# A change to a kernel

A Trainium2 kernel in Tile for eight cores. Each change is traced through the code before it is run; then its result is given, and at the end why.

## The inputs

From the reference program:

~~~python
kernel_name = 'mk_conv_preact_d2_conv_nchw128_fa776f'
_drawn_inputs = setup_float32
def setup_float32(seed: int = 0):
    np.random.seed(seed)
    _w = jnp.asarray
    def _rec_inputs():
        import jax
        import jax.numpy as jnp
        _gk = jax.random.key(0)
        x = -0.0003929 + 0.9999 * jax.random.normal(jax.random.fold_in(_gk, 1), (8, 128, 128, 128), jnp.float32)
        return x
    x = _rec_inputs()
    def _L0_conv_setup():
        import jax, jax.numpy as jnp
        import numpy as np
        HEADS = 4
        DIM_HEAD = 32
        DIM = 128
        HIDDEN = HEADS * DIM_HEAD
        key = jax.random.key(0)
        k1, k2, k3, k4 = jax.random.split(key, 4)
        B, C, H, W = (8, DIM, 128, 128)
        x = jax.random.normal(k1, (B, C, H, W), dtype=jnp.float32)
        w_qkv = jax.random.normal(k2, (3 * HIDDEN, DIM), dtype=jnp.float32) * (1.0 / np.sqrt(DIM))
        w_out = jax.random.normal(k3, (DIM, HIDDEN), dtype=jnp.float32) * (1.0 / np.sqrt(HIDDEN))
        b_out = jax.random.normal(k4, (DIM,), dtype=jnp.float32) * 0.01
        return {'x': x, 'w_qkv': w_qkv, 'w_out': w_out, 'b_out': b_out}
    _L0_conv_all = _L0_conv_setup()
    _L0_conv_in = {k: v for k, v in _L0_conv_all.items() if k in ('w_qkv', 'w_out', 'b_out', )}
    del _L0_conv_all
    def _L1_conv_setup():
        import jax, jax.numpy as jnp
        import numpy as np
        K = 3
        OUT = 128
        PAD = K // 2
        key = jax.random.key(0)
        k1, k2 = jax.random.split(key)
        x = jax.random.normal(k1, (32, 128, 56, 56), dtype=jnp.float32)
        weight = jax.random.normal(k2, (K * K * OUT, 128), dtype=jnp.float32) * 0.05
        return {'x': x, 'weight': weight}
    _L1_conv_all = _L1_conv_setup()
    _L1_conv_in = {k: v for k, v in _L1_conv_all.items() if k in ('weight', )}
    del _L1_conv_all
    return {
        "x": x,
        "L0_conv_w_qkv": _L0_conv_in["w_qkv"],
        "L0_conv_w_out": _L0_conv_in["w_out"],
        "L0_conv_b_out": _L0_conv_in["b_out"],
        "L1_conv_weight": _L1_conv_in["weight"],
    }
def setup_float32(seed=0):
    import zlib
    import numpy as np
    out = dict(_drawn_inputs(seed))
    spreads = {}
    factors = {'L0_conv_b_out': 6.295}
    for name, (base, spread) in spreads.items():
        noise = np.random.default_rng([zlib.crc32(name.encode()), seed]).standard_normal(out[name].shape)
        drawn = base * np.exp(spread * noise) if base else spread * noise
        out[name] = jnp.asarray(drawn.astype(out[name].dtype))
    for name, factor in factors.items():
        out[name] = (out[name] * factor).astype(out[name].dtype)
    return out
def setup_inputs():
    return {k: jnp.asarray(v).astype(jnp.bfloat16) for k, v in setup_float32(0).items()}
~~~

## The kernel

This version passes the check below.

~~~python
import numpy as np
import concourse.bass as bass
import concourse.tile as tile
from contextlib import ExitStack
from concourse import mybir
from concourse.libnrt import ArmIdentity
from concourse.kernels.custom_comms.operand import get_peer_info
F32 = mybir.dt.float32
BF = mybir.dt.bfloat16
I32 = mybir.dt.int32
ALU = mybir.AluOpType
ACTF = mybir.ActivationFunctionType
ENG = mybir.EngineType
G = 4
NR = G
R = 128 // G
PX = R * 128
CR = 8
NC = R // CR
CPX = CR * 128
NSLOT = 4
HW = 16384
def input_shard_spec():
    return {}
def _core_of_rank(arm, r):
    want = arm.logical - arm.logical % 8 + r
    base = int(arm) - int(arm) % 8
    for k in range(base, base + 8):
        a = ArmIdentity(k, n=128)
        if a.logical == want:
            return a
    raise AssertionError("no such core")
def kernel(tc, ins, outs):
    nc = tc.nc
    out = outs[0]
    x_in = ins["x"]
    wqkv, wout = ins["L0_conv_w_qkv"], ins["L0_conv_w_out"]
    bout, wconv = ins["L0_conv_b_out"], ins["L1_conv_weight"]
    eye = np.eye(128, dtype=np.float32)
    ga = np.kron(np.eye(32, dtype=np.float32), np.full((4, 4), 0.25, np.float32))
    msk = np.kron(np.eye(4, dtype=np.float32), np.ones((32, 32), np.float32))
    consts = nc.inline_tensor(np.concatenate([eye, ga, msk], 1), name="consts_k")
    import ml_dtypes
    eye_d = nc.inline_tensor(eye.astype(ml_dtypes.bfloat16), name="eye_k")
    edge = np.ones((8, 128, 4), np.float32)
    for r in range(8):
        edge[r, :, 0] = 0.0 if r % G == 0 else 1.0
        edge[r, :, 1] = 0.0 if r % G == G - 1 else 1.0
    edge[:, :, 2:4] = edge[:, :, 0:2] - 1.0
    edges = nc.inline_tensor(edge, name="edges_k")
    pid = nc.partition_id()
    h = pid % G
    grp = pid // G
    es = ExitStack()
    with es:
        cst = es.enter_context(tc.sbuf_pool(name="cst", bufs=1))
        big = es.enter_context(tc.sbuf_pool(name="big", bufs=1))
        sm = es.enter_context(tc.sbuf_pool(name="sm", bufs=2))
        ps = es.enter_context(tc.psum_pool(name="ps", bufs=1))
        xs = []
        def new_x():
            xs.append(big.tile([128, R + 2, 128], BF, name="x", bufs=4))
        for k in range(NR):
            new_x()
        def load_x(k, parts):
            n = R // parts
            for j in range(parts):
                nc.sync.dma_start(out=xs[k][:, 1 + j * n:1 + (j + 1) * n, :],
                                  in_=x_in[bass.ds(grp * NR + k, 1), :, bass.ds(h * R + j * n, n), :].rearrange("b c h w -> c (b h) w"))
        def load_halo(k):
            for (row, dst) in (((h * R + 127) % 128, 0), ((h * R + R) % 128, R + 1)):
                nc.sync.dma_start(out=xs[k][:, dst, :],
                                  in_=x_in[bass.ds(grp * NR + k, 1), :, bass.ds(row, 1), :].rearrange("b c h w -> c (b h w)"))
        warm = cst.tile([128, 512], BF, name="warm")
        nc.vector.memset(warm[:], 0.0)
        wact = cst.tile([128, 1], F32, name="wact")
        eyeb = cst.tile([128, 128], BF, name="eyeb")
        nc.scalar.dma_start(out=eyeb[:], in_=eye_d[:, :])
        nc.scalar.activation(out=wact[:], in_=warm[:, 0:1], func=ACTF.Exp)
        load_x(0, 4)
        wq_l = cst.tile([128, 3, 128], BF, name="wq_l")
        nc.sync.dma_start(out=wq_l[:], in_=wqkv[:, :].rearrange("(t d) c -> d t c", t=3))
        ct = cst.tile([128, 384], F32, name="ct")
        nc.sync.dma_start(out=ct[:], in_=consts[:, :])
        wo_l = cst.tile([128, 128], BF, name="wo_l")
        nc.sync.dma_start(out=wo_l[:], in_=wout[:, :])
        bo = cst.tile([128, 1], BF, name="bo")
        nc.sync.dma_start(out=bo[:], in_=bout[:].rearrange("(c o) -> c o", o=1))
        ed = cst.tile([128, 4], F32, name="ed")
        nc.sync.dma_start(out=ed[:], in_=edges[bass.ds(pid, 1), :, :].rearrange("a p f -> p (a f)"))
        load_halo(0)
        load_x(1, 4)
        wc_l = cst.tile([128, 9, 128], BF, name="wc_l")
        def load_rest():
            nc.vector.memset(wc_l[:, 0, 0:1], 0.0)
            nc.vector.memset(xs[2][:, 1, 0:1], 0.0)
            nc.sync.dma_start(out=wc_l[:], in_=wconv[:, :].rearrange("(t o) i -> o t i", t=9))
            load_x(2, 4)
            load_halo(1)
            load_halo(2)
            load_x(3, 4)
            load_halo(3)
        eyef, gaf, mskf = ct[:, 0:128], ct[:, 128:256], ct[:, 256:384]
        onesf = cst.tile([128, 128], F32, name="onesf")
        nc.vector.memset(onesf[:], 1.0)
        xTs = []
        for i in range(2):
            xt = big.tile([128, R, 130], BF, name=f"xT{i}")
            nc.vector.memset(xt[:, :, 128:130], 1.0)
            xTs.append(xt)
        xTs = [xTs[k % 2] for k in range(NR)]
        wkT = cst.tile([128, 128], BF, name="wkT")
        wvT = cst.tile([128, 128], BF, name="wvT")
        woT = cst.tile([128, 128], BF, name="woT")
        wcT = cst.tile([128, 9, 128], BF, name="wcT")
        bof = cst.tile([128, 1], F32, name="bof")
        cU = cst.tile([128, 3, 384], BF, name="cU")
        eyen = cst.tile([128, 128], BF, name="eyen")
        nc.gpsimd.tensor_scalar(out=eyen[:], in0=eyeb[:], scalar1=-1.0, scalar2=None, op0=ALU.mult)
        ex1 = [big.tile([128, G, 130], F32, name=f"exa{k}") for k in range(2)] * 2
        ex2 = [big.tile([128, G, 130], F32, name=f"exb{k}") for k in range(2)] * 2
        land = [big.tile([128, 7, CPX], BF, name=f"land{s}") for s in range(NSLOT)]
        def weights_early():
            wt_ps = ps.tile([128, 8, 128], BF, name="wt_ps", tag="wk", bufs=3)
            nc.tensor.transpose(wt_ps[:, 0], wq_l[:, 1], eyeb[:])
            nc.vector.tensor_copy(out=wkT[:], in_=wt_ps[:, 0])
        def weights_mid():
            wt_ps = ps.tile([128, 8, 128], BF, name="wt_ps2", tag="wk", bufs=3)
            nc.tensor.transpose(wt_ps[:, 1], wq_l[:, 2], eyeb[:])
            nc.tensor.transpose(wt_ps[:, 2], wo_l[:], eyeb[:])
            nc.vector.tensor_copy(out=wvT[:], in_=wt_ps[:, 1])
            nc.vector.tensor_copy(out=woT[:], in_=wt_ps[:, 2])
            nc.vector.tensor_copy(out=bof[:], in_=bo[:])
        def weights_late(q):
            ctp = ps.tile([128, 8, 128], BF, name="ctp", tag="wk", bufs=3)
            for t in range(3):
                nc.tensor.transpose(ctp[:, t], wc_l[:, q * 3 + t], eyeb[:])
            nc.vector.tensor_copy(out=wcT[:, q * 3:(q + 1) * 3], in_=ctp[:, 0:3])
        def weights_planes():
            g = [wcT[:, q * 3:(q + 1) * 3].rearrange("p t o -> p (t o)") for q in range(3)]
            t02 = cst.tile([128, 384], F32, name="t02")
            nc.gpsimd.tensor_add(out=t02[:], in0=g[0], in1=g[2])
            nc.gpsimd.tensor_add(out=cU[:, 1], in0=t02[:], in1=g[1])
            nc.gpsimd.tensor_sub(out=cU[:, 2], in0=t02[:], in1=g[1])
        st = [dict() for _ in range(NR)]
        NP = R // 2
        def halo(k):
            nc.vector.tensor_scalar(out=xs[k][:, 0, :], in0=xs[k][:, 0, :], scalar1=ed[:, 0:1], scalar2=None, op0=ALU.mult)
            nc.vector.tensor_scalar(out=xs[k][:, R + 1, :], in0=xs[k][:, R + 1, :], scalar1=ed[:, 1:2], scalar2=None, op0=ALU.mult)
        def new_v(k):
            st[k]["v"] = big.tile([128, 4, NP, 128], BF, name="v", bufs=2)
        def plane(k, j, half, eng):
            x, v = xs[k], st[k]["v"]
            i0, n = half * (NP // 2), NP // 2
            def d(q):
                return x[:, 2 * i0 + q:2 * i0 + q + 2 * n - 1:2, :]
            a, b, op = ((0, 2, ALU.subtract), (1, 2, ALU.add), (2, 1, ALU.subtract), (1, 3, ALU.subtract))[j]
            eng.tensor_tensor(out=v[:, j, i0:i0 + n, :], in0=d(a), in1=d(b), op=op)
        def rsqrt16(v, tag):
            y0 = sm.tile([128, 1], F32, name="y0" + tag)
            u = [sm.tile([128, 1], F32, name=f"u{i}" + tag) for i in range(2)]
            w = [sm.tile([128, 1], F32, name=f"w{i}" + tag) for i in range(2)]
            def seed():
                nc.vector.tensor_scalar(out=y0[:].bitcast(I32), in0=v[:].bitcast(I32), scalar1=-0.5, scalar2=float(0x5f3759df),
                                        op0=ALU.mult, op1=ALU.add)
            def step(i):
                y = (y0, w[0])[i]
                nc.vector.scalar_tensor_tensor(out=u[i][:], in0=y[:], scalar=v[:], in1=y[:], op0=ALU.mult, op1=ALU.mult)
                nc.vector.scalar_tensor_tensor(out=w[i][:], in0=u[i][:], scalar=(-3.0, -12.0)[i], in1=y[:],
                                               op0=ALU.add, op1=ALU.mult)
            return [seed, lambda: step(0), lambda: step(1), w[1]]
        def stage1(k, on_act=(1, 3)):
            s = st[k]
            xT = xTs[k]
            ng = R // 8
            tps = {}
            def evac(g, b0, b1, act):
                src, dst = tps[g][:, b0:b1], xT[:, g * 8 + b0:g * 8 + b1, 0:128]
                if act:
                    nc.scalar.copy(out=dst, in_=src)
                else:
                    nc.vector.tensor_copy(out=dst, in_=src)
            def t_(g, half):
                x = xs[k]
                if half == 0:
                    tps[g] = ps.tile([128, 8, 128], BF, name="tp", tag="wk", bufs=3)
                for b in range(half * 4, half * 4 + 4):
                    nc.tensor.transpose(tps[g][:, b], x[:, 1 + g * 8 + b, :], eyeb[:])
                if half == 1:
                    evac(g, 0, 8, g in on_act)
            def m_(g, half):
                if g == 0 and half == 0:
                    s["gram"] = ps.tile([128, 512], F32, name="gram", tag="acc", bufs=1)
                for b in range(half * 4, half * 4 + 4):
                    blk = g * 8 + b
                    nc.tensor.matmul(s["gram"][:, 0:129], lhsT=xT[:, blk, 0:128], rhs=xT[:, blk, 0:129],
                                     start=(blk == 0), stop=(blk == R - 1))
                if g == ng - 1 and half == 1:
                    (nc.scalar.copy if k > 1 else nc.vector.tensor_copy)(out=ex1[k][:, 0, 0:129], in_=s["gram"][:, 0:129])
            order = [(t_, 0), (t_, 1)]
            for g in range(2, ng):
                order += [(t_, g), (m_, g - 2)]
            order += [(m_, ng - 2), (m_, ng - 1)]
            return [(lambda f=f, g=g, hf=hf: f(g, hf)) for f, g in order for hf in (0, 1)]
        def stats(k):
            s = st[k]
            def a_():
                gt = sm.tile([128, 129], F32, name="gt")
                nc.vector.tensor_reduce(out=gt[:], in_=ex1[k][:, :, 0:129].rearrange("p g f -> p f g"),
                                        axis=mybir.AxisListType.X, op=ALU.add)
                mE = sm.tile([128, 2], F32, name="mE")
                nc.vector.tensor_scalar(out=mE[:, 0:1], in0=gt[:, 128:129], scalar1=1.0 / HW, scalar2=None, op0=ALU.mult)
                junk = sm.tile([128, 128], F32, name="junk", tag="junk", bufs=1)
                nc.vector.tensor_tensor_reduce(out=junk[:], in0=gt[:, 0:128], in1=eyef, scale=1.0 / HW, scalar=1e-5,
                                               op0=ALU.mult, op1=ALU.add, accum_out=mE[:, 1:2])
                s.update(gt=gt, mE=mE)
            def b0():
                g1p = ps.tile([128, 512], F32, name="g1p", tag="ms", bufs=1)
                nc.tensor.matmul(g1p[:, 0:2], lhsT=gaf, rhs=s["mE"][:], start=True, stop=True)
                g1 = sm.tile([128, 2], F32, name="g1")
                nc.vector.tensor_copy(out=g1[:], in_=g1p[:, 0:2])
                ve = sm.tile([128, 1], F32, name="ve")
                nc.vector.scalar_tensor_tensor(out=ve[:], in0=g1[:, 0:1], scalar=g1[:, 0:1], in1=g1[:, 1:2],
                                               op0=ALU.mult, op1=ALU.subtract, reverse1=True)
                s.update(g1=g1, newton=rsqrt16(ve, "a"))
            def b3():
                y = s["newton"][-1]
                wkTs = sm.tile([128, 128], BF, name="wkTs")
                nc.vector.tensor_scalar(out=wkTs[:], in0=wkT[:], scalar1=y[:], scalar2=0.0625, op0=ALU.mult, op1=ALU.mult)
                r1 = sm.tile([128, 1], F32, name="r1")
                nc.vector.tensor_scalar(out=r1[:], in0=y[:], scalar1=0.0625, scalar2=None, op0=ALU.mult)
                s.update(r1=r1, wkTs=wkTs)
            def nw(i):
                s["newton"][i]()
            return [a_, b0, lambda: nw(0), lambda: nw(1), lambda: (nw(2), b3())]
        def stats_late(k):
            s = st[k]
            def a_():
                mE, g1, r1 = s["mE"], s["g1"], s["r1"]
                dg = sm.tile([128, 3, 128], F32, name="dg", bufs=1)
                for i, v in enumerate((mE[:, 0:1], g1[:, 0:1], r1[:])):
                    nc.scalar.activation(out=dg[:, i], in_=eyef, func=ACTF.Identity, scale=v)
                s["dg"] = dg
            def b_():
                mE, g1, r1, gt, dg = s["mE"], s["g1"], s["r1"], s["gt"], s["dg"]
                bcp = ps.tile([128, 384], F32, name="bcp", tag="wk", bufs=3)
                nc.tensor.matmul(bcp[:], lhsT=onesf[:], rhs=dg[:].rearrange("p a b -> p (a b)"), start=True, stop=True)
                bc = sm.tile([128, 384], F32, name="bc")
                nc.scalar.copy(out=bc[:], in_=bcp[:])
                g1bc = bc[:, 128:256]
                wqs = sm.tile([128, 128], BF, name="wqs")
                nc.vector.tensor_tensor(out=wqs[:], in0=wq_l[:, 0], in1=bc[:, 256:384], op=ALU.mult)
                covx = sm.tile([128, 130], F32, name="covx")
                junk2 = sm.tile([128, 128], F32, name="junk2", bufs=1)
                nc.vector.tensor_scalar(out=junk2[:], in0=bc[:, 0:128], scalar1=mE[:, 0:1], scalar2=None, op0=ALU.mult)
                nc.vector.scalar_tensor_tensor(out=covx[:, 0:128], in0=gt[:, 0:128], scalar=1.0 / HW, in1=junk2[:],
                                               op0=ALU.mult, op1=ALU.subtract)
                nc.vector.tensor_sub(out=covx[:, 128:129], in0=mE[:, 0:1], in1=g1[:, 0:1])
                nc.vector.tensor_copy(out=covx[:, 129:130], in_=g1[:, 0:1])
                gb = sm.tile([128, 1], F32, name="gb")
                nc.vector.tensor_add(out=gb[:], in0=g1[:, 0:1], in1=bof[:])
                s.update(g1bc=g1bc, wqs=wqs, covx=covx, gb=gb)
            return [a_, b_]
        def stage2(k):
            s = st[k]
            x, xT = xs[k], xTs[k]
            ng = R // 4
            eTs = {}
            def k_(g):
                wkTs = s["wkTs"]
                kp = ps.tile([128, 4, 128], F32, name="kp", tag="wk", bufs=3)
                for b in range(4):
                    nc.tensor.matmul(kp[:, b], lhsT=x[:, 1 + g * 4 + b, :], rhs=wkTs[:], start=True, stop=True)
                eTs[g] = big.tile([128, 4, 128], BF, name="eT", bufs=4)
                nc.scalar.activation(out=eTs[g][:], in_=kp[:], func=ACTF.Exp)
            def a_(g):
                if g == 0:
                    s["pacc"] = ps.tile([128, 512], F32, name="pacc", tag="acc", bufs=1)
                for b in range(4):
                    blk = g * 4 + b
                    nc.tensor.matmul(s["pacc"][:, 0:129], lhsT=eTs[g][:, b], rhs=xT[:, blk, 0:129],
                                     start=(blk == 0), stop=(blk == R - 1))
                if g == ng - 1:
                    (nc.scalar.copy if k > 1 else nc.vector.tensor_copy)(out=ex2[k][:, 0, 0:129], in_=s["pacc"][:, 0:129])
            order = [(k_, 0), (k_, 1), (k_, 2)]
            for g in range(3, ng):
                order += [(k_, g), (a_, g - 3)]
            order += [(a_, ng - 3), (a_, ng - 2), (a_, ng - 1)]
            return [(lambda f=f, g=g: f(g)) for f, g in order]
        def chain(k):
            s = st[k]
            def mt(n, dt=F32):
                return ps.tile([128, n], dt, name="mp", tag="ms", bufs=1)
            def c0():
                P = sm.tile([128, 129], F32, name="P")
                nc.vector.tensor_reduce(out=P[:], in_=ex2[k][:, :, 0:129].rearrange("p g f -> p f g"),
                                        axis=mybir.AxisListType.X, op=ALU.add)
                rS = sm.tile([128, 1], F32, name="rS")
                nc.vector.reciprocal(out=rS[:], in_=P[:, 128:129])
                pn = sm.tile([128, 128], BF, name="pn")
                nc.vector.scalar_tensor_tensor(out=pn[:], in0=P[:, 0:128], scalar=rS[:], in1=s["g1bc"][:],
                                               op0=ALU.mult, op1=ALU.subtract)
                s["pn"] = pn
            def c1():
                pnTp = mt(128, BF)
                nc.tensor.transpose(pnTp[:], s["pn"][:], eyeb[:])
                pnT = sm.tile([128, 128], BF, name="pnT")
                if k:
                    nc.scalar.activation(out=pnT[:], in_=pnTp[:], func=ACTF.Identity, scale=s["r1"][:])
                else:
                    nc.vector.tensor_scalar(out=pnT[:], in0=pnTp[:], scalar1=s["r1"][:], scalar2=None, op0=ALU.mult)
                s["pnT"] = pnT
            def c2():
                cxp = mt(128)
                nc.tensor.matmul(cxp[:], lhsT=s["pnT"][:], rhs=wvT[:], start=True, stop=True)
                cx = sm.tile([128, 128], BF, name="cx")
                nc.vector.tensor_tensor(out=cx[:], in0=cxp[:], in1=mskf, op=ALU.mult)
                s["cx"] = cx
            def c3():
                up = mt(128)
                nc.tensor.matmul(up[:], lhsT=s["cx"][:], rhs=s["wqs"][:], start=True, stop=True)
                u = sm.tile([128, 128], BF, name="u")
                (nc.scalar.copy if k else nc.vector.tensor_copy)(out=u[:], in_=up[:])
                s["u"] = u
            def c4():
                u = s["u"]
                mp = mt(256)
                nc.tensor.matmul(mp[:, 0:128], lhsT=u[:], rhs=woT[:], start=True, stop=True)
                nc.tensor.matmul(mp[:, 128:256], lhsT=woT[:], rhs=u[:], start=True, stop=True)
                aT = sm.tile([128, 128], F32, name="aT")
                nc.vector.tensor_add(out=aT[:], in0=mp[:, 0:128], in1=eyef)
                a = sm.tile([128, 128], F32, name="a")
                nc.vector.tensor_add(out=a[:], in0=mp[:, 128:256], in1=eyef)
                ab = sm.tile([128, 128], BF, name="ab")
                nc.scalar.copy(out=ab[:], in_=a[:])
                s.update(a=a, aT=aT, ab=ab)
            def c5():
                a, aT, covx, gb = s["a"], s["aT"], s["covx"], s["gb"]
                acp = mt(130)
                nc.tensor.matmul(acp[:], lhsT=aT[:], rhs=covx[:], start=True, stop=True)
                s2 = sm.tile([128, 2], F32, name="s2")
                vc = sm.tile([128, 1], F32, name="vc")
                junk3 = sm.tile([128, 128], F32, name="junk3", tag="junk", bufs=1)
                nc.vector.tensor_tensor_reduce(out=junk3[:], in0=acp[:, 0:128], in1=a[:], scale=1.0, scalar=1e-5,
                                               op0=ALU.mult, op1=ALU.add, accum_out=vc[:])
                nc.vector.tensor_add(out=s2[:, 0:1], in0=acp[:, 128:129], in1=gb[:])
                nc.vector.scalar_tensor_tensor(out=s2[:, 1:2], in0=s2[:, 0:1], scalar=s2[:, 0:1], in1=vc[:],
                                               op0=ALU.mult, op1=ALU.add)
                bp = sm.tile([128, 1], F32, name="bp")
                nc.vector.tensor_sub(out=bp[:], in0=gb[:], in1=acp[:, 129:130])
                s.update(s2=s2, bp=bp)
            def c6():
                bp = s["bp"]
                g2p = mt(2)
                nc.tensor.matmul(g2p[:], lhsT=gaf, rhs=s["s2"][:], start=True, stop=True)
                g2 = sm.tile([128, 2], F32, name="g2")
                nc.vector.tensor_copy(out=g2[:], in_=g2p[:, 0:2])
                ve = sm.tile([128, 1], F32, name="ve2")
                nc.vector.scalar_tensor_tensor(out=ve[:], in0=g2[:, 0:1], scalar=g2[:, 0:1], in1=g2[:, 1:2],
                                               op0=ALU.mult, op1=ALU.subtract, reverse1=True)
                d2 = sm.tile([128, 1], F32, name="d2")
                nc.vector.tensor_sub(out=d2[:], in0=bp[:], in1=g2[:, 0:1])
                *nwt, y = rsqrt16(ve, "b")
                run(nwt)
                ar = sm.tile([128, 128], BF, name="ar")
                nc.vector.tensor_scalar(out=ar[:], in0=s["a"][:], scalar1=y[:], scalar2=0.0625, op0=ALU.mult, op1=ALU.mult)
                beta = sm.tile([128, 1], BF, name="beta")
                nc.vector.tensor_scalar(out=beta[:], in0=d2[:], scalar1=y[:], scalar2=0.0625, op0=ALU.mult, op1=ALU.mult)
                s.update(ar=ar, beta=beta)
                s["wp"] = sm.tile([128, 4, 384], BF, name="wp")
            def c7(q):
                ar, wp = s["ar"], s["wp"]
                wpp = ps.tile([128, 384], F32, name="wpp", tag="wk", bufs=3)
                if q in (0, 3):
                    nc.tensor.matmul(wpp[:], lhsT=ar[:], rhs=wcT[:, 2 * q:2 * q + 3].rearrange("p t o -> p (t o)"), start=True, stop=True)
                else:
                    for t in (1, 0, 2):
                        nc.tensor.matmul(wpp[:, t * 128:(t + 1) * 128], lhsT=ar[:], rhs=cU[:, q, t * 128:(t + 1) * 128],
                                         start=True, stop=(t != 1))
                        if t == 1:
                            nc.tensor.matmul(wpp[:, 128:256], lhsT=s["ab"][:], rhs=(eyeb, eyen)[q - 1][:], start=False, stop=True)
                hf = 0.5 if q in (1, 2) else 1.0
                if k or q in (1, 2):
                    nc.scalar.mul(out=wp[:, q], in_=wpp[:], mul=hf)
                else:
                    nc.vector.tensor_scalar(out=wp[:, q], in0=wpp[:], scalar1=hf, scalar2=None, op0=ALU.mult)
            def c8():
                bp, beta = s["bp"], s["beta"]
                b9p = mt(9)
                for t in range(9):
                    nc.tensor.matmul(b9p[:, t:t + 1], lhsT=wcT[:, t], rhs=beta[:], start=True, stop=True)
                bt = sm.tile([128, 3, 3], F32, name="bt")
                nc.vector.tensor_copy(out=bt[:], in_=b9p[:].rearrange("p (a b) -> p a b", a=3))
                hx = sm.tile([128, 3, 3], F32, name="hx")
                nc.vector.tensor_reduce(out=hx[:, :, 1], in_=bt[:], axis=mybir.AxisListType.X, op=ALU.add)
                nc.vector.tensor_sub(out=hx[:, :, 0], in0=hx[:, :, 1], in1=bt[:, :, 0])
                nc.vector.tensor_sub(out=hx[:, :, 2], in0=hx[:, :, 1], in1=bt[:, :, 2])
                bd = sm.tile([128, 3], F32, name="bd")
                nc.vector.scalar_tensor_tensor(out=bd[:], in0=hx[:, 0], scalar=bp[:], in1=hx[:, 1], op0=ALU.add, op1=ALU.add)
                nc.vector.tensor_add(out=bd[:], in0=bd[:], in1=hx[:, 2])
                s.update(bd=bd, hx=hx)
            def c9():
                hx = s["hx"]
                df = sm.tile([128, 2, 3], F32, name="df")
                (nc.vector if k else nc.gpsimd).tensor_scalar(out=df[:, 0], in0=hx[:, 0], scalar1=ed[:, 2:3], scalar2=None, op0=ALU.mult)
                (nc.vector if k else nc.gpsimd).tensor_scalar(out=df[:, 1], in0=hx[:, 2], scalar1=ed[:, 3:4], scalar2=None, op0=ALU.mult)
                rb = sm.tile([128, 2, 128], BF, name="rb")
                (nc.scalar.copy if k else nc.gpsimd.tensor_copy)(out=rb[:, :, 1:127], in_=df[:, :, 1:2].to_broadcast([128, 2, 126]))
                (nc.scalar.copy if k else nc.gpsimd.tensor_copy)(out=rb[:, :, 0:1], in_=df[:, :, 0:1])
                (nc.scalar.copy if k else nc.gpsimd.tensor_copy)(out=rb[:, :, 127:128], in_=df[:, :, 2:3])
                s.update(rb=rb)
            return [c0, c1, c2, c3, c4, c5, c6, lambda: c7(1), c8, lambda: c7(2), lambda: c7(3), lambda: c7(0), c9]
        ys = {}
        def conv(k, c, part=None):
            n = 4 if part is None else 2
            p0 = 2 * part if part else 0
            s = st[k]
            def u_(j, i):
                v, wp, bd, rb = s["v"], s["wp"], s["bd"], s.get("rb")
                if i == 0:
                    if j == 1 and not part:
                        ys[k, c] = big.tile([128, CPX], BF, name="y", bufs=4)
                    s["cp"] = ps.tile([128, 4, 128], F32, name="cp", tag="cv", bufs=3)[:, 0:n]
                cp = s["cp"]
                dx = (0, -1, 1)[i]
                ca, cb = max(0, -dx), min(128, 128 - dx)
                nc.tensor.matmul(cp[:, :, ca:cb], lhsT=wp[:, j, (dx + 1) * 128:(dx + 2) * 128],
                                 rhs=v[:, j, c * 4 + p0:c * 4 + p0 + n, ca + dx:cb + dx], start=(i == 0), stop=(i == 2))
                if i != 2:
                    return
                y4 = ys[k, c][:].rearrange("p (h r w) -> p h r w", r=2, w=128)[:, p0:p0 + n]
                if j == 1:
                    s1 = big.tile([128, 4, 128], BF, name="s1", bufs=2)[:, 0:n]
                    nc.scalar.activation(out=s1[:, :, 1:127], in_=cp[:, :, 1:127], func=ACTF.Identity, bias=bd[:, 1:2])
                    nc.scalar.activation(out=s1[:, :, 0:1], in_=cp[:, :, 0:1], func=ACTF.Identity, bias=bd[:, 0:1])
                    nc.scalar.activation(out=s1[:, :, 127:128], in_=cp[:, :, 127:128], func=ACTF.Identity, bias=bd[:, 2:3])
                    s["s1"] = s1
                elif j == 2:
                    s1 = s["s1"]
                    s2 = big.tile([128, 4, 128], BF, name="s2", bufs=2)[:, 0:n]
                    nc.scalar.copy(out=s2[:], in_=cp[:])
                    p = big.tile([128, 4, 128], BF, name="p", bufs=2)[:, 0:n]
                    nc.vector.tensor_add(out=p[:], in0=s1[:], in1=s2[:])
                    q = big.tile([128, 4, 128], BF, name="q", bufs=2)[:, 0:n]
                    nc.vector.tensor_sub(out=q[:], in0=s1[:], in1=s2[:])
                    s.update(p=p, q=q)
                elif j == 0:
                    p = s["p"]
                    if c == 0 and not part:
                        nc.vector.tensor_add(out=p[:, 0], in0=p[:, 0], in1=rb[:, 0])
                    nc.vector.tensor_add(out=y4[:, :, 0, :], in0=cp[:], in1=s["p"][:])
                else:
                    q = s["q"]
                    if c == NC - 1:
                        nc.vector.tensor_add(out=q[:, 3], in0=q[:, 3], in1=rb[:, 1])
                    nc.vector.tensor_sub(out=y4[:, :, 1, :], in0=s["q"][:], in1=cp[:])
            return [(lambda j=j, i=i: u_(j, i)) for j in (1, 2, 3, 0) for i in range(3)]
        def run(units):
            for u in units:
                u()
        def weave(prim, at):
            for i, u in enumerate(prim):
                run(at.get(i, ()))
                u()
            for i in sorted(at):
                if i >= len(prim):
                    run(at[i])
        def spread(sec, first, step):
            return {first + step * i: [u] for i, u in enumerate(sec)}
        def send_ex(cc, ex, k, sem):
            for arm in tc.SwitchCoreId([ENG.Pool], n=128):
                rank = arm.logical % 8
                for j in range(1, G):
                    peer = get_peer_info(arm.pa, _core_of_rank(arm, rank ^ j).pa)
                    cc.remote_dma(ex[k][:, j, 0:129], ex[k][:, 0, 0:129], remote_sem=cc.sems[sem],
                                  pid=peer.peer_pid, routing_id=peer.peer_routing_id, dma_engine_mask=peer.peer_dma_mask)
            n = 16 * (min(G, 4) - 1) + (32 if G == 8 else 0)
            cc.wait_inc(cc.sems[sem], n, acquire=[ex[k][:, 1:G, :]])
        def step_no(k, c):
            return k * NC + c
        def out_rows(img, hh, c):
            r0 = hh * R + c * CR
            return out[img, :, r0:r0 + CR, :].rearrange("c h w -> c (h w)")
        relay = {0: (1,), 1: (2, 3, 4), 4: (5, 6, 7)}
        def credit(cc, s):
            slot = s % NSLOT
            for arm in tc.SwitchCoreId([ENG.Pool], n=128):
                rank = arm.logical % 8
                if rank in relay and rank != 0:
                    cc.wait_inc(cc.sems[CRED + slot], 8 if rank == 4 else 16, block_collective=True)
                for r in relay.get(rank, ()):
                    peer = get_peer_info(arm.pa, _core_of_rank(arm, r).pa)
                    cc.remote_sem_update(cc.sems[CRED + slot], pid=peer.peer_pid, routing_id=peer.peer_routing_id,
                                         dma_engine_mask=peer.peer_dma_mask,
                                         release=[land[slot][:, :, :]] if rank == 0 else [])
        def send_y(cc, k, c, part=None):
            s = step_no(k, c)
            slot = s % NSLOT
            lo, hi = (0, CPX) if part is None else (part * CPX // 2, (part + 1) * CPX // 2)
            y = ys[k, c][:, lo:hi]
            def sem(b):
                return cc.sems[HALF + b] if part else cc.sems[(OUT, OUT2)[b] + slot]
            for arm in tc.SwitchCoreId([ENG.Pool, ENG.SP], n=128):
                rank = arm.logical % 8
                if rank != 0:
                    if s >= NSLOT and rank not in relay:
                        cc.wait_inc(cc.sems[CRED + slot], 16, block_collective=True)
                    peer = get_peer_info(arm.pa, _core_of_rank(arm, 0).pa)
                    cc.remote_dma(land[slot][:, rank - 1, lo:hi], y, remote_sem=sem(0 if rank < 4 else 1),
                                  pid=peer.peer_pid, routing_id=peer.peer_routing_id, dma_engine_mask=peer.peer_dma_mask)
                else:
                    nc.sync.dma_start(out=out_rows(k, 0, c)[:, lo:hi], in_=y)
                    for (b, n, r0, r1) in ((0, 48, 1, 4), (1, 32, 4, 8)):
                        cc.wait_inc(sem(b), n, acquire=[land[slot][:, r0 - 1:r1 - 1, lo:hi]])
                        for r in range(r0, r1):
                            nc.sync.dma_start(out=out_rows((r // G) * NR + k, r % G, c)[:, lo:hi], in_=land[slot][:, r - 1, lo:hi])
            if NSLOT <= s + 2 < NR * NC and part != 0:
                credit(cc, s + 2)
        E1, E2 = 0, NR
        OUT = 2 * NR
        OUT2 = OUT + NSLOT
        CRED = OUT2 + NSLOT
        HALF = CRED + NSLOT
        class Item:
            def __init__(self, fn, pe=0.0, post=(), need=(), lag=0.0, after=()):
                self.fn, self.pe, self.post, self.need, self.lag, self.after = fn, pe, post, need, lag, after
                self.then = ()
                self.free = 0.0
                self.done = False
                self.fin = 0.0
                self.tag = None
                self.closer = self
        HOP = 0.25
        def schedule(cc):
            t = {"pe": 0.0, "dve": 0.0, "act": 0.0, "pool": 0.0}
            first = Item(None)
            first.done = True
            banks = {"cv": [], "wk": [], "ms": []}
            cap = {"cv": 3, "wk": 3, "ms": 1}
            def blocker(it):
                b = banks[it.tag] if it.tag else []
                return [b[-cap[it.tag]].closer] if it.tag and len(b) >= cap[it.tag] else []
            def ready(it):
                return max([n.fin for n in it.need] + [b.free for b in blocker(it)], default=0.0) + it.lag
            def able(it):
                return all(b.done for b in blocker(it)) and all(n.done for n in it.need) and all(n.done for n in it.then) and all(n.done for n in it.after)
            def head_engine(it):
                return "pe" if it.pe else (it.post[0][0] if it.post else None)
            def issue(it):
                now = ready(it)
                if it.tag:
                    banks[it.tag].append(it)
                if it.pe:
                    t["pe"] = now = max(t["pe"], now) + it.pe
                    now = max([now + HOP] + [n.fin for n in it.then])
                for e, d in it.post:
                    t[e] = now = max(t[e], now) + d
                    now += HOP
                    if not it.free or e == "dve" and it.tag != "wk" and it.post[0][0] != "act":
                        it.free = now
                it.fin = now if (it.pe or it.post) else max(now, t["pe"])
                it.fn()
                it.done = True
            def seq(fns, costs, need=(), lag=0.0, after=()):
                out_ = []
                for i, (f, (pe, post)) in enumerate(zip(fns, costs)):
                    out_.append(Item(f, pe, post, need=list(need) if i == 0 else [out_[-1]],
                                     lag=lag if i == 0 else 0.0, after=list(after) if i == 0 else []))
                return out_
            D = lambda d: [("dve", d)]
            A = lambda d: [("act", d)]
            G_ = lambda d: [("pool", d)]
            W = {}
            stat, late, chn, S, E1i, E2i, sendE1, sendE2, V, C = ({} for _ in range(10))
            wv = nc.vector
            def mk_stats(k, need, after):
                stat[k] = seq(stats(k), [(0, D(1.0)), (0.05, D(0.35)), (0, D(0.07)), (0, D(0.55)), (0, D(0.8))], need, 2.6, after)
                stat[k][1].tag = "ms"
                mk_late(k, [stat[k][-1]], [])
            def mk_late(k, need, after):
                late[k] = seq(stats_late(k), [(0, A(0.9)), (0.8, A(0.45) + D(0.8))], need, 0.0, after)
                late[k][1].tag = "wk"
            def mk_chain(k, need, after):
                B = A if k else D
                chn[k] = seq(chain(k), [(0, D(1.2)), (0.07, B(0.2)), (0.07, D(0.2)), (0.07, B(0.2)), (0.13, D(0.4)),
                                        (0.3, D(0.75)), (0.05, D(2.2)), (0.25, A(0.42)), (0.3, D(0.8)), (0.25, A(0.42)), (0.2, B(0.42)),
                                        (0.2, B(0.42)), (0, D(0.3) + A(0.35) if k else G_(1.5))], need, 2.6 if k else 1.8, after)
                for x in (8, 9, 10, 11):
                    chn[k][x].need = [chn[k][6]]
                chn[k][12].need = [chn[k][8]]
                for x in (1, 2, 3, 4, 5, 6, 8):
                    chn[k][x].tag = "ms"
                for x in (7, 9, 10, 11):
                    chn[k][x].tag = "wk"
            def mk_s1(k, need, after):
                units = stage1(k, on_act=(0, 1, 2, 3))
                post = {1: A(0.9), 3: A(0.9), 5: A(0.9), 9: A(0.9), 15: A(0.2) if k > 1 else D(0.2)}
                its = [Item(u, 0.25, post.get(i, []), need=list(need) if i == 0 else []) for i, u in enumerate(units)]
                ev = {0: its[1], 1: its[3], 2: its[5], 3: its[9]}
                for i, g in ((6, 0), (10, 1), (12, 2), (14, 3)):
                    its[i].need = [ev[g]]
                its[15].after = list(after)
                for i in (0, 2, 4, 8):
                    its[i].tag = "wk"
                    its[i].closer = its[i + 1]
                return its
            def mk_s2(k, need, after):
                units = stage2(k)
                its = [Item(u, 0.26) for u in units]
                ki = [0, 1, 2] + [3 + 2 * i for i in range(5)]
                ai = [4 + 2 * i for i in range(5)] + [13, 14, 15]
                for n, i in enumerate(ki):
                    its[i].post = A(0.48)
                    its[i].need = list(need) if n < 3 else []
                    its[i].tag = "wk"
                for n, i in enumerate(ai):
                    its[i].need = [its[ki[n]]]
                its[15].post = A(0.2) if k > 1 else D(0.2)
                its[15].after = list(after)
                return its
            def mk_v(k, after):
                fns = [lambda: (halo(k) if k else None, new_v(k) if k else None)]
                cst_ = [(0, D(0.33))]
                if k == 0:
                    fns = [lambda: plane(0, 2, 0, wv), lambda: plane(0, 0, 0, wv), lambda: plane(0, 3, 0, wv)]
                    cst_ = [(0, D(0.6))] * 3
                    dv = ((1, 1), (2, 1))
                    W[k] = [Item(lambda j=j: plane(0, j, 1, nc.gpsimd), 0, G_(2.1), after=[chn[0][12]]) for j in (0, 3)]
                else:
                    dv = ((1, 0), (2, 0), (1, 1), (2, 1))
                for j, hf in dv:
                    fns.append(lambda j=j, hf=hf: plane(k, j, hf, wv))
                    cst_.append((0, D(0.6)))
                V[k] = seq(fns, cst_, after=after)
                if k:
                    W[k] = [Item(lambda j=j, hf=hf: plane(k, j, hf, nc.gpsimd), 0, G_(2.1), after=[V[k][0]]) for hf in (0, 1) for j in (0, 3)]
            def mk_conv(k):
                for c in range(NC):
                    its = []
                    for part in ((0, 1) if (k, c) == (0, 0) else (None,)):
                        f = 1.0 if part is None else 0.5
                        post = {2: A(0.46 + 0.4 * f), 5: A(0.2 + 0.28 * f) + D(0.2 + 0.47 * f), 8: D(0.06 + 0.54 * f), 11: D(0.06 + 0.54 * f)}
                        for i, u in enumerate(conv(k, c, part)):
                            it = Item(u, 0.262 * f, post.get(i, []))
                            if i % 3 == 0:
                                it.need = [chn[k][(7, 9, 10, 11)[i // 3]]]
                                it.tag = "cv"
                                it.closer = None
                            if i == 2:
                                it.then = [chn[k][8]]
                            if i == 11 and c == 0 and not part:
                                it.then = [chn[k][12]]
                            if i == 8 and c == NC - 1:
                                it.then = [chn[k][12]]
                            its.append(it)
                            if i % 3 == 2:
                                its[-3].closer = it
                        its.append(Item(lambda k=k, c=c, part=part: send_y(cc, k, c, part), need=[its[-1]]))
                    C[k, c] = its
            sent2 = {0: first}
            mk_chain(0, [first], [])
            mk_late(1, [], [chn[0][6]])
            mk_v(0, [])
            sS = mk_s1(2, [], [chn[0][0]])
            sE1 = {2: Item(lambda: send_ex(cc, ex1, 2, E1 + 2), 0, G_(0.4), need=[sS[-1]])}
            s2_1 = mk_s2(1, [], [chn[0][0]])
            sE2 = {1: Item(lambda: send_ex(cc, ex2, 1, E2 + 1), 0, G_(0.4), need=[s2_1[-1]])}
            mk_stats(2, [sE1[2]], [chn[0][-1]])
            mk_chain(1, [sE2[1]], [late[1][-1]])
            s2_2 = mk_s2(2, [stat[2][-1]], [chn[0][0]])
            sE2[2] = Item(lambda: send_ex(cc, ex2, 2, E2 + 2), 0, G_(0.4), need=[s2_2[-1]])
            s1_3 = mk_s1(3, [], [chn[1][0]])
            sE1[3] = Item(lambda: send_ex(cc, ex1, 3, E1 + 3), 0, G_(0.4), need=[s1_3[-1]])
            mk_conv(0)
            mk_conv(1)
            end = {k: C[k, NC - 1][-1] for k in (0, 1)}
            s1_3[0].after = [C[0, 0][-1]]
            mk_stats(3, [sE1[3]], [chn[1][-1]])
            s2_3 = mk_s2(3, [stat[3][-1]], [chn[1][0]])
            sE2[3] = Item(lambda: send_ex(cc, ex2, 3, E2 + 3), 0, G_(0.4), need=[s2_3[-1]])
            mk_chain(2, [sE2[2]], [late[2][-1]])
            chn[2][6].after = [end[0]]
            mk_conv(2)
            mk_chain(3, [sE2[3]], [late[3][-1]])
            chn[3][6].after = [end[1]]
            mk_conv(3)
            mk_v(1, [C[0, 0][-1]])
            mk_v(2, [end[0]])
            mk_v(3, [end[1]])
            for k in range(NR):
                for c in range(NC):
                    for i in C[k, c]:
                        i.after = [V[k][-1], W[k][-1]] if c >= 2 else [V[k][2], W[k][1]] if k else [V[k][2]]
            S = sS + [sE1[2]] + s2_1 + [sE2[1]] + s1_3 + [sE1[3]] + s2_2 + [sE2[2]] + s2_3 + [sE2[3]]
            hot = [chn[0], late[1], chn[1], stat[2], late[2], stat[3], chn[2], late[3], chn[3]]
            cold = [V[k] for k in range(NR)] + [W[k] for k in range(NR)]
            conv_q = [(k * NC + c, i, it) for k in range(NR) for c in range(NC) for i, it in enumerate(C[k, c])]
            t0 = None
            AHEAD = 2
            HG = (1, 0)
            TOL, DUE = 0.15, [-3.0, 1.9, 10.5, 11.9, 24.1, 30.3, 35.2, 35.3, 61.0, 61.9, 62.2, 72.6, 84.0, 94.5, 97.1, 97.1, 103.6]
            while conv_q or S or any(hot) or any(cold):
                cand = []
                for q in hot:
                    if q and able(q[0]) and (q is chn[0] or not conv_q or conv_q[0][:2] >= HG):
                        it = q[0]
                        e = head_engine(it)
                        r = ready(it) - max(t["pe"], t[e])
                        if e != "pe" and t[e] > t["pe"] + 1.5:
                            r = max(r, t[e] - t["pe"] - 1.0)
                        cand.append((max(r, 0.0), 0, q))
                if conv_q:
                    s_, i_, it = conv_q[0]
                    due = 0.0 if t0 is None else t0 + DUE[s_] + (DUE[s_ + 1] - DUE[s_]) * i_ / len(C[s_ // NC, s_ % NC])
                    if able(it) and (t["pe"] >= due - 6.0 or sE2[3].done):
                        late_ = t["pe"] >= due
                        cand.append((max(ready(it) - t["pe"], 0.0), (-0.5 if (s_, i_) < HG else 1) if late_ else 3, conv_q))
                if S and able(S[0]):
                    cand.append((0.0 if S[0].pe == 0 else max(ready(S[0]) - t["pe"], 0.0), 2 if S[0].pe else -1, S))
                for q in cold:
                    if q and able(q[0]):
                        e = q[0].post[0][0]
                        kk = cold.index(q) % NR
                        soon = conv_q and conv_q[0][0] >= kk * NC - AHEAD
                        if t[e] <= t["pe"] + (1.2 if soon else 0.3):
                            cand.append((0.0, 0.5, q))
                        else:
                            cand.append((t[e] - t["pe"], 4, q))
                if not cand:
                    t["pe"] += 0.5
                    continue
                good = [c for c in cand if c[0] <= TOL]
                if good:
                    q = min(good, key=lambda c: c[1])[2]
                else:
                    q = min(cand, key=lambda c: (c[0], c[1]))[2]
                it = q.pop(0)
                if q is conv_q:
                    it = it[2]
                    if t0 is None:
                        t0 = max(t["pe"], ready(it))
                issue(it)
        allbuf = [e[:, :, :] for e in ex1[:2] + ex2[:2] + land]
        with tc.collective(replica_groups=[list(range(8))], shared_outs=allbuf, sems=HALF + 2) as cc:
            with tc.manual_schedule(engines={ENG.PE, ENG.Activation, ENG.DVE, ENG.Pool}):
                def keep_warm(n):
                    wm = ps.tile([128, 512], F32, name="wm", tag="cv", bufs=3)
                    for i in range(n):
                        nc.tensor.matmul(wm[:], lhsT=warm[:, 0:128], rhs=warm[:], start=True, stop=True)
                keep_warm(9)
                s1 = stage1(0) + stage1(1, on_act=(1, 2, 3))
                s1[14:20] = s1[16:20] + s1[14:16]
                s_ = stats(0)
                weave(s1, {20: [lambda: send_ex(cc, ex1, 0, E1)], 22: [weights_early], 24: s_[0:1] + [load_rest, lambda: halo(0)], 27: [lambda: keep_warm(2)], 28: s_[1:]})
                keep_warm(4)
                send_ex(cc, ex1, 1, E1 + 1)
                la, lb = stats_late(0)
                s_ = stats(1)
                V, GP = nc.vector, nc.gpsimd
                new_v(0)
                weave(stage2(0), {1: [la], 3: [weights_mid], 5: [lb],
                                  7: [lambda: weights_late(1)], 8: [s_[0]],
                                  9: [lambda: weights_late(0)], 10: [s_[1]],
                                  11: [lambda: weights_late(2)], 12: s_[2:4], 13: [lambda: plane(0, 1, 0, V)], 14: s_[4:]})
                send_ex(cc, ex2, 0, E2)
                weights_planes()
                schedule(cc)
~~~

## The check

Each version is built for the chip and then run in the instruction-level simulator with its race detector on. The run must end, and the outputs must be finite and agree with the reference within bounds. A version can fail by a data race, a semaphore race, a deadlock, NaN or inf, wrong values, a read of memory that it has not written, or a refusal by the build. The simulator fills memory that was never written with NaN and refuses most reads of bytes that still belong to an earlier tile. Tile gives a tile its slot at its first write; tiles of one tag take their slots in the order in which the code first writes them, while other ready work may be reordered; a deadlock over slots is found when the kernel is built.

## Change 1, to the kernel above

~~~diff
--- before.py
+++ after.py
@@ -239,14 +239,17 @@
                 mE, g1, r1 = s["mE"], s["g1"], s["r1"]
                 dg = sm.tile([128, 3, 128], F32, name="dg", bufs=1)
                 for i, v in enumerate((mE[:, 0:1], g1[:, 0:1], r1[:])):
-                    nc.scalar.activation(out=dg[:, i], in_=eyef, func=ACTF.Identity, scale=v)
+                    if k:
+                        nc.scalar.activation(out=dg[:, i], in_=eyef, func=ACTF.Identity, scale=v)
+                    else:
+                        nc.vector.tensor_scalar(out=dg[:, i], in0=eyef, scalar1=v, scalar2=None, op0=ALU.mult)
                 s["dg"] = dg
             def b_():
                 mE, g1, r1, gt, dg = s["mE"], s["g1"], s["r1"], s["gt"], s["dg"]
                 bcp = ps.tile([128, 384], F32, name="bcp", tag="wk", bufs=3)
                 nc.tensor.matmul(bcp[:], lhsT=onesf[:], rhs=dg[:].rearrange("p a b -> p (a b)"), start=True, stop=True)
                 bc = sm.tile([128, 384], F32, name="bc")
-                nc.scalar.copy(out=bc[:], in_=bcp[:])
+                (nc.scalar.copy if k else nc.vector.tensor_copy)(out=bc[:], in_=bcp[:])
                 g1bc = bc[:, 128:256]
                 wqs = sm.tile([128, 128], BF, name="wqs")
                 nc.vector.tensor_tensor(out=wqs[:], in0=wq_l[:, 0], in1=bc[:, 256:384], op=ALU.mult)
@@ -531,6 +534,7 @@
                 self.tag = None
                 self.closer = self
         HOP = 0.25
+        WCT, X2T = 0.5, 0.5
         def schedule(cc):
             t = {"pe": 0.0, "dve": 0.0, "act": 0.0, "pool": 0.0}
             first = Item(None)
@@ -659,11 +663,23 @@
                     C[k, c] = its
             sent2 = {0: first}
             mk_chain(0, [first], [])
-            mk_late(1, [], [chn[0][6]])
+            mk_stats(1, [first], [])
+            for it in stat[1]:
+                it.lag = 0.0
+            late[1][0].after = [chn[0][6]]
+            wl = [Item(lambda q=q: weights_late(q), 0.2, D(0.27)) for q in (1, 0, 2)]
+            for it in wl:
+                it.tag = "wk"
+            wl[0].lag = WCT
+            wl.append(Item(weights_planes, 0, G_(2.7), need=[wl[2]]))
+            for x in (7, 9, 10, 11):
+                chn[0][x].need = chn[0][x].need + [wl[3] if x in (7, 9) else wl[2]]
+            wq = [wl]
             mk_v(0, [])
             sS = mk_s1(2, [], [chn[0][0]])
+            sS[0].lag = X2T
             sE1 = {2: Item(lambda: send_ex(cc, ex1, 2, E1 + 2), 0, G_(0.4), need=[sS[-1]])}
-            s2_1 = mk_s2(1, [], [chn[0][0]])
+            s2_1 = mk_s2(1, [stat[1][-1]], [chn[0][0]])
             sE2 = {1: Item(lambda: send_ex(cc, ex2, 1, E2 + 1), 0, G_(0.4), need=[s2_1[-1]])}
             mk_stats(2, [sE1[2]], [chn[0][-1]])
             mk_chain(1, [sE2[1]], [late[1][-1]])
@@ -692,7 +708,7 @@
                     for i in C[k, c]:
                         i.after = [V[k][-1], W[k][-1]] if c >= 2 else [V[k][2], W[k][1]] if k else [V[k][2]]
             S = sS + [sE1[2]] + s2_1 + [sE2[1]] + s1_3 + [sE1[3]] + s2_2 + [sE2[2]] + s2_3 + [sE2[3]]
-            hot = [chn[0], late[1], chn[1], stat[2], late[2], stat[3], chn[2], late[3], chn[3]]
+            hot = [chn[0], wl, stat[1], late[1], chn[1], stat[2], late[2], stat[3], chn[2], late[3], chn[3]]
             cold = [V[k] for k in range(NR)] + [W[k] for k in range(NR)]
             conv_q = [(k * NC + c, i, it) for k in range(NR) for c in range(NC) for i, it in enumerate(C[k, c])]
             t0 = None
@@ -702,7 +718,7 @@
             while conv_q or S or any(hot) or any(cold):
                 cand = []
                 for q in hot:
-                    if q and able(q[0]) and (q is chn[0] or not conv_q or conv_q[0][:2] >= HG):
+                    if q and able(q[0]) and (q is chn[0] or q is wl or q is stat[1] or not conv_q or conv_q[0][:2] >= HG):
                         it = q[0]
                         e = head_engine(it)
                         r = ready(it) - max(t["pe"], t[e])
@@ -749,19 +765,12 @@
                         nc.tensor.matmul(wm[:], lhsT=warm[:, 0:128], rhs=warm[:], start=True, stop=True)
                 keep_warm(9)
                 s1 = stage1(0) + stage1(1, on_act=(1, 2, 3))
-                s1[14:20] = s1[16:20] + s1[14:16]
                 s_ = stats(0)
-                weave(s1, {20: [lambda: send_ex(cc, ex1, 0, E1)], 22: [weights_early], 24: s_[0:1] + [load_rest, lambda: halo(0)], 27: [lambda: keep_warm(2)], 28: s_[1:]})
-                keep_warm(4)
+                weave(s1, {16: [lambda: send_ex(cc, ex1, 0, E1)], 18: [weights_early], 20: s_[0:1] + [load_rest, lambda: halo(0)], 28: s_[1:]})
                 send_ex(cc, ex1, 1, E1 + 1)
                 la, lb = stats_late(0)
-                s_ = stats(1)
                 V, GP = nc.vector, nc.gpsimd
                 new_v(0)
-                weave(stage2(0), {1: [la], 3: [weights_mid], 5: [lb],
-                                  7: [lambda: weights_late(1)], 8: [s_[0]],
-                                  9: [lambda: weights_late(0)], 10: [s_[1]],
-                                  11: [lambda: weights_late(2)], 12: s_[2:4], 13: [lambda: plane(0, 1, 0, V)], 14: s_[4:]})
+                weave(stage2(0), {2: [la], 4: [weights_mid], 6: [lb], 11: [lambda: plane(0, 1, 0, V)]})
                 send_ex(cc, ex2, 0, E2)
-                weights_planes()
                 schedule(cc)
~~~

### Trace

1. Hunks in order.
 - `stats_late`: for k=0 the three `dg` writes move from ScalarE to VectorE, and so does the copy of `bcp` (PSUM, tag `wk`) to `bc`.
 - Constants `WCT, X2T` are added.
 - Before `mk_v(0)`: `stats(1)` becomes queue `stat[1]`. `weights_late(1,0,2)` and `weights_planes` become queue `wl`, with needs on `chn[0][7,9,10,11]`. `late[1][0].after` is set, `sS[0]` gets a lag, and `s2_1` needs `stat[1][-1]`.
 - `hot` and its gate gain `wl` and `stat[1]`.
 - The opening weave: the reorder of `s1[14:20]` goes, positions shift, two `keep_warm` calls go, the late weights and `stats(1)` leave the weave, and the direct call of `weights_planes` goes.

2. Operands of the `dg` branch. `nc.vector.tensor_scalar(out=dg[:, i], in0=eyef, scalar1=v, ...)` has fp32 SBUF [128,128] input and a [128,1] fp32 pointer scalar, which VectorE takes. `tensor_copy(out=bc[:], in_=bcp[:])` reads one PSUM input of 384 fp32 (1536 B, inside a 2 KiB bank) and writes SBUF. The arithmetic is unchanged: the identity scaled per row. Both are legal.

3. Opening weave. With `ng = 4`, each `stage1` has 4+4+4+4 = 16 units, so units 0..15 are image 0 and 16..31 image 1. Does `send_ex(cc, ex1, 0, E1)` at 16 precede the write of `ex1[0][:, 0]`? `weave` runs `at[i]` before unit i, and the copy belongs to unit 15 (`g == ng - 1 and half == 1`). It follows the write.

4. Tag `acc`, bufs=1. `gram` of image 0 opens at unit 6 and is copied at unit 15; `gram` of image 1 opens at unit 16+6 = 22. Removing the swap pulls neither earlier than the other's copy. Tag `wk`: `weights_early` at 18 falls after units 16 and 17 have filled and evacuated a `tp`, so no half-filled tile is held. Position 20 also falls between whole `tp` pairs.

5. Reads of the moved units. `stats(0)[0]` at 20 reads `ex1[0]` after the send with its `acquire` at 16. `s_[1:]` at 28 writes `wkTs` from `wkT`, made at 18. `stage2(0)` reads `wkTs` after that. `la` at 2 precedes `lb` at 6; `bof`, read by `lb`, is written by `weights_mid` at 4. `g1bc` and `wqs` exist before chain 0. `plane(0, 1, 0, V)` at 11 follows `new_v(0)`, and `halo(0)` ran at 20. The removed `keep_warm` matmuls only read `warm` and are never consumed, so no needed wait leaves with them.

6. `wcT` before its readers. Only 7, 9, 10 and 11 gained needs, yet `c8` at index 8 reads `wcT[:, t]` for all nine taps. Can it be emitted before `wl[2]`? `chn[0]` is popped from the front, index 7 precedes 8, and 7 needs `wl[3]`, which needs `wl[2]`; `able` demands `n.done`. `wl` is itself popped in order, so taps 3–5, 0–2, 6–8 and then `cU` are all written first. This closes.
 Chains 1 to 3 also read `wcT`. Those queues are admitted only when `conv_q[0][:2] >= HG` with HG = (1, 0), that is after conv step 0, whose units need `chn[0][7]`. The weights are done by then.

7. Does the Python loop come to rest? The gate lists `wl` and `stat[1]` explicitly, so neither waits for conv step 0. `late[1]` waits for conv, but conv step 0 does not need it. `s2_1` waits for `stat[1][-1]`, whose only outside need is `first`. `sS[15]` waits for `chn[0][0]`, also rooted in `first`. No cycle.

8. Slots in the schedule. `stat[1][1]` carries tag `ms` (cap 1), as do chain units 1–6 and 8; each unit reads its PSUM tile inside itself. `wl[0..2]` carry `wk`; if `sS[4]` is half-filled, a third later tile is blocked on its closer `sS[5]`, which has no tag. Tile therefore meets no crossed slot order.
 In `sm` (bufs=2), `gt`, `mE`, `g1`, `r1` of image 2 take image 0's slots. `stat[2]` is `after` `chn[0][-1]`, so all image 0 readers come earlier. Image 3 follows `chn[1][-1]`. `wkTs` of image 3 follows `s2_1` in `S`.

9. Shared buffers across cores: `ex1[2]` is `ex1[0]`, `ex1[3]` is `ex1[1]`. Could a peer overwrite `ex1[1]` while the moved `stat[1]` still reads it? The peer's image 3 copy is after `chn[1][0]`, which needs this core's `ex2[1]`. That is sent after `s2_1`, whose matmuls read `wkTs` computed from the `ex1[1]` sums. The data chain holds.

10. `ex2[2]` is `ex2[0]`, read by `c0` on VectorE. A peer's write follows this core's `ex1[2]` send, so does `c0` precede that send in fact and not only in emission? Run the first picks: `stat[1][0]` takes VectorE to 1.0, a cold plane to 1.6. Then `wl[0]` (lag 0.5) puts PE at 0.7 and VectorE at 1.87. Then `chn[0][0]` is ready and takes VectorE to 3.07. `wl[1]` and `wl[2]` follow to 3.61, and they hold `wk` banks until about 3.6 and 3.9.
 So `sS` is still near its start when `chn[0][1]` becomes ready at 3.32 with priority 0. That transpose waits for `pn` from `c0` and is emitted on PE before `sS[15]`'s matmuls, which start and complete in program order as the Trainium skill states for MATMULs on the tensor engine page. The send follows them.

11. The like pair for `ex2[1]`/`ex2[3]` rests on the emission order of `s1_3[15]` and `chn[1][1]` much later. The diff leaves its rules alone but shifts times; the order cannot be run by hand this far, so a residual risk stays.

12. Pool order and cross-core waits. `weights_planes` now sits among the sends. If Pool meets `sE1[2]` first, peers' sends need only `sS`, not `cU`. Semaphore indices and counts (16·3 = 48) are unchanged, and each core emits one program. `wc_l`'s DMA waits for its VectorE memset and for nothing behind `wl[0]`, so a PE stalled on `wl[0]` is released.

13. Weighing: the riskiest new access is `c8`'s read of `wcT`, closed by `chn[0][x].need + [wl[3] if x in (7, 9) else wl[2]]` together with front-popping. Nothing found fails. The forecast is a pass, with a race from shifted emission order as the remaining doubt.

Verdict before the run: it passes the check (chance of passing: 83 in 100).

### Result

The version passed the check.

## Why change 1 passed

A near version read memory that it had not written, or went out of bounds:

~~~text
concourse.bass_interp.WorkerFailure: Worker process crashed during simulation: 1 (exit code 1), 2 (exit code 1), 3 (exit code 1), 4 (exit code 1), 5 (exit code 1), 6 (exit code 1), 7 (exit code 1), 8 (exit code 1)
Worker 1 raised RuntimeError: Attempt to read data for sbuf tensor bof_154 (id: 26) accessed memory that's uninitialized
(The other workers' errors are in this exception's `raised`, and on stderr.)
~~~

From that version to this one:

~~~diff
--- before.py
+++ after.py
@@ -772,5 +772,5 @@
                 V, GP = nc.vector, nc.gpsimd
                 new_v(0)
-                weave(stage2(0), {2: [la], 6: [lb], 9: [weights_mid], 11: [lambda: plane(0, 1, 0, V)]})
+                weave(stage2(0), {2: [la], 4: [weights_mid], 6: [lb], 11: [lambda: plane(0, 1, 0, V)]})
                 send_ex(cc, ex2, 0, E2)
                 schedule(cc)
~~~

The weakest place is where pieces of a fixed weave change position relative to their producers. `lb` executes `nc.vector.tensor_add(out=gb[:], in0=g1[:, 0:1], in1=bof[:])`, and `bof` has a single writer, `nc.vector.tensor_copy(out=bof[:], in_=bo[:])`, inside `weights_mid`. Dependencies come from the order in which the code writes instructions, so a read written before its only write has nothing to wait for.

This version has `{2: [la], 4: [weights_mid], 6: [lb], 11: ...}`. `weave` runs `at[4]` before `at[6]`, so `bof` is filled and the add waits for it.

The near version has `6: [lb], 9: [weights_mid]`. The add is then written first, and the simulator stops on `sbuf tensor bof_154 ... uninitialized`. The message names the tensor; the reader, `gb`, follows from the code because no other line reads `bof`. The rule, a producer written ahead of its reader, comes from the code and the message.

The other moved producers keep it too. `wvT` and `woT` come from the same `weights_mid`, before `schedule(cc)` emits chain 0. `wcT` and `cU` are written by `wl`, and `chn[0][7]` needs `wl[3]`, which needs `wl[2]`. Since `chn[0]` is taken from the front, `c8`, which reads all nine taps, follows.

On a chip. No chip run of this version is shown, and a pass in the simulator leaves that open.

The trace in hindsight. The forecast was right. Step 5 decided it: it named `bof`, its reader `lb` at 6 and its writer `weights_mid` at 4, exactly the pair the near version reverses. Step 6 closed the same question for `wcT`.

Step 4 holds: position 20 runs before unit 20, which is the first half of `(t_, 2)` of image 1, and units 18 and 19 have closed the pair before it.

Step 10 is false in the time 3.32 for `chn[0][1]`: `stat[1][1]` is picked right after `wl[2]` and holds the one `ms` bank until 4.21, so `chn[0][1]` is ready only then. By that time only the first few units of `sS` are issued, so the step's conclusion stands. Step 9 overstates "The data chain holds": `after` fixes emission order only, so it leans on the same order of `s1_3[15]` and `chn[1][1]` that step 11 leaves open. Step 11 says its order could not be run by hand. The pass settles these orders for the simulated run; other timings are not run.

To carry over. When pieces of a fixed weave change position, list every tile each piece reads, small ones such as a bias included, and check that the piece which writes it keeps a lower position than the reader.
